# A change to a kernel

A Trainium2 kernel in raw Bass. Each change is traced through the code before it is run; then its result is given, and at the end why.

## The inputs

The reference program's inputs, by name, type and shape:

~~~text
L0_attn_x: float32 [8, 256, 256]
L0_attn_W_Q: float32 [256, 256]
L0_attn_W_K: float32 [128, 256]
L0_attn_W_V: float32 [128, 256]
L0_attn_W_O: float32 [256, 256]
L0_ffn_gate_w: float32 [8, 256]
L0_ffn_router_bias: float32 [8]
L0_ffn_W1: float32 [8, 256, 176]
L0_ffn_W3: float32 [8, 256, 176]
L0_ffn_W2: float32 [8, 176, 256]
L0_ffn_sw1: float32 [352, 256]
L0_ffn_sw3: float32 [352, 256]
L0_ffn_sw2: float32 [256, 352]
L1_attn_W_in: float32 [768, 256]
L1_attn_b_in: float32 [768]
L1_attn_W_out: float32 [256, 256]
L1_attn_b_out: float32 [256]
L1_ffn_w1: float32 [704, 256]
L1_ffn_w2: float32 [704, 256]
L1_ffn_w3: float32 [256, 704]
~~~

## The kernel

This version passes the check below. Parts that the changes do not touch are left out, as marked.

~~~python
from contextlib import ExitStack
import numpy as np
import concourse.bass as bass
from concourse import mybir
F32 = mybir.dt.float32
F32R = mybir.dt.float32r
U32 = mybir.dt.uint32
ALU = mybir.AluOpType
ACT = mybir.ActivationFunctionType
AX = mybir.AxisListType
P = 128
D = 256
KD = D // P
BATCHES = 8
S = 256
NT = S // P
HEADS, KV, G, DH = 16, 8, 2, 16
EXPERTS, INTER, SHARED = 8, 176, 2
GROUPS = SHARED + EXPERTS
HID = GROUPS * INTER
CHUNKS = -(-HID // P)
FFN_HID = 704
FGROUPS = FFN_HID // INTER
FCHUNKS = -(-FFN_HID // P)
PAIR = 2 * INTER
W13 = GROUPS * PAIR + EXPERTS
LN_EPS = 1e-5
NORM_EPS2 = 1e-24
QUANT_EPS = 1e-8
O_QKV = 0
O_WO = O_QKV + KD * (D + 2 * P)
O_W13 = O_WO + KD * D
O_W2 = O_W13 + KD * W13
O_WIN = O_W2 + CHUNKS * D
O_WOUT = O_WIN + KD * 3 * D
WCOLS = O_WOUT + KD * D
PIECES = 8
PW = -(-(WCOLS - O_W13) // PIECES)
WCUTS = [0, O_W13] + [min(O_W13 + PW * (n + 1), WCOLS) for n in range(PIECES)]
TW = KD * FFN_HID
STAGE = max(PW, FCHUNKS * D, TW, O_W13)
SLOTS = 3
SCHED = "00" + "0010110101010110110110" + "1111111" + "1111110110"
ZSTEP = P
ZHALF = 3 * P + 2 * DH
ZCOLS = 2 * ZHALF + DH
def zwindow(head):
    kv = head // G
    return (kv // 4) * ZHALF + DH + ZSTEP * (kv % 4) - DH * (head % 8)
def group_start(gi):
    return gi * PAIR + (EXPERTS if gi else 0)
def build(nc, x, wpack, tern1, tern2, tern3, rbias, b_in, b_out, rope0, rope1, eye, out):
    ctx = ExitStack()
    with ctx:
        def sb(name, cols, dt=F32, where=ctx):
            return where.enter_context(nc.sbuf_tensor(name, [P, cols], dt))
        def sem(name):
            return ctx.enter_context(nc.semaphore(name))
# ... lines 59 to 75 left out
        a_ve = sb("a_ve", NT)
        a_rstd = sb("a_rstd", NT)
        nmax = [sb(f"nmax{i}", NT) for i in range(2)]
        rsum = [sb(f"rsum{i}", NT) for i in range(2)]
        rrec = [sb(f"rrec{i}", NT) for i in range(2)]
        b_st = sb("b_st", NT * 6)
        b_mv = sb("b_mv", NT * 2)
        b_ve = sb("b_ve", NT)
# ... lines 84 to 111 left out
        cT_hi = sb("cT_hi", NT * D, F32R)
        cT_lo = sb("cT_lo", NT * D, F32R)
        pr = [sb(f"pr{i}", NT * S) for i in range(2)]
# ... lines 115 to 122 left out
        hid = sb("hid", HID)
        th = [sb(f"th{i}", INTER) for i in range(2)]
# ... lines 125 to 129 left out
        bank = [ctx.enter_context(nc.psum_tensor(f"bank{i}", [P, 512], F32)) for i in range(8)]
        bS, bPT, bC = bank[0:2], bank[2], bank[3]
        bG, bTB, bY = bank[4:6], bank[6], bank[7]
        bHT = [bTB, bG[1]]
        def v2(t, a):
            return t[:, :].rearrange("p (a n) -> p a n", a=a)
        x_t, xA_t, xB_t, hA_t, hB_t = (v2(t, NT) for t in (xA, xA, xB, hA, hB))
# ... lines 137 to 140 left out
        def W(part, at, k, width, a, b):
            return part[:, at + k * width + a:at + k * width + b]
# ... lines 143 to 150 left out
        a_qkv, a_raw, a_rope, a_zhi, a_zlo, a_sthi, a_stlo = (
            sem(f"a_{n}") for n in ("qkv", "raw", "rope", "zhi", "zlo", "sthi", "stlo"))
        a_stT, a_stev_act, a_stev_dve = sem("a_stT"), sem("a_stev_act"), sem("a_stev_dve")
        a_score, a_nmax, a_exp, a_rrec, a_prob = (sem(f"a_{n}") for n in ("score", "nmax", "exp", "rrec", "prob"))
        a_pps, a_phi, a_plo, a_pv = (sem(f"a_{n}") for n in ("pps", "phi", "plo", "pv"))
        a_chi, a_clo, a_wo, a_xmid = (sem(f"a_{n}") for n in ("chi", "clo", "wo", "xmid"))
        b_chain, b_xcopy, b_mv_r, b_ve_r, b_rstd_r, b_h_r = (sem(f"b_{n}") for n in ("chain", "xcopy", "mv_r", "ve_r", "rstd_r", "h_r"))
        b_hps, b_hhi, b_hlo = sem("b_hps"), sem("b_hhi"), sem("b_hlo")
        b_grp, b_route, b_gate, b_th, b_up, b_silu, b_hid = (sem(f"b_{n}") for n in ("grp", "route", "gate", "th", "up", "silu", "hid"))
        b_tps, b_thi, b_tlo, b_down, b_res1 = (sem(f"b_{n}") for n in ("tps", "thi", "tlo", "down", "res1"))
# ... lines 161 to 163 left out
        def at(b, per, k):
            return b * per + k
        NLN = 3
        NM, NF = NT * GROUPS, NT * FGROUPS
        NG = NM + NF
        TQ, FQ = -(-CHUNKS // 4), -(-FCHUNKS // 4)
        NQ = NT * (TQ + FQ)
        def chunks_of(n_hid, q):
            return [(c, min(P, n_hid - c * P)) for c in range(4 * q, min(4 * q + 4, -(-n_hid // P)))]
        def groups_for(n_hid, q):
            return min(-(-(4 * q + 4) * P // INTER), n_hid // INTER)
        def sets_at(n_hid, slot, lag):
            n, nq = n_hid // INTER, -(-(-(-n_hid // P)) // 4)
            return [(t, q) for t in range(NT) for q in range(nq) if t * n + groups_for(n_hid, q) + lag == slot]
        MLP_SLOTS = NM + 2
        FFN_SLOTS = NF + 2
        LN1_EARLY = GROUPS + 2
        NT_B = (NLN + 1) * NT
        A_SLOTS = 6 + HEADS + 3 + 2
        B_SLOTS = 2 + MLP_SLOTS + 7 + FFN_SLOTS
        PREP_SLOTS = PIECES + 4
        A_BEHIND = a_schedule(B_SLOTS, A_SLOTS)
        def together(first, second, n_first, n_second, behind):
            done = 0
            for i in range(n_first):
                next(first)
                for _ in range(behind[i]):
                    next(second)
                    done += 1
            assert done == n_second and next(first, None) is None and next(second, None) is None
        def program(eng, prepare, stream_a, stream_b):
            together(stream_a(0), prepare(), A_SLOTS, PREP_SLOTS, [1 if i < PREP_SLOTS else 0 for i in range(A_SLOTS)])
            with eng.Fori(0, BATCHES - 1) as b:
                together(stream_b(b), stream_a(b + 1), B_SLOTS, A_SLOTS, A_BEHIND)
            for _ in stream_b(BATCHES - 1):
                pass
        def vview(ps, u):
            a = D + P + u * 4 * DH
            return ps[:, a:a + 4 * DH].rearrange("p (v d) -> p v d", d=DH)
        def zview(z, t, u):
            first, step = 1 + u * (ZHALF // DH), ZSTEP // DH
            return z[:, t * ZCOLS:(t + 1) * ZCOLS].rearrange("p (c d) -> p c d", d=DH)[:, first:first + 3 * step + 1:step, :]
        def stack_dst(j, t):
            dst = qT if j < 2 else kT
            a = 4 * j if j < 2 else 0
            return dst[:, :].rearrange("p (k n) -> p k n", n=S)[:, a:a + 4, t * P:(t + 1) * P]
# ... lines 210 to 233 left out
            def load_x(b):
                sp.wait_ge(b_xcopy, at(b - 1, 1, 1))
                sp.wait_ge(b_h_r, at(b - 1, NLN * NT, NT))
                sp.dma_start(xA_t, x_b[b]).then_inc(x_in, 16)
            def store(b):
                sp.wait_ge(b_fin, at(b, NT, NT))
                sp.dma_start(out_b[b], xB_t).then_inc(xB_free, 16)
# ... lines 241 to 246 left out
        def _(pool):
# ... lines 248 to 255 left out
            def prepare():
                for _ in range(PREP_SLOTS):
                    yield
            def rstd(mv, ve, rs, s_mv, s_ve, s_rs, n_mv, n, t0=0, t1=NT):
                pool.wait_ge(s_mv, n_mv)
                nc.gpsimd.tensor_tensor(ve[:, t0:t1], v2(mv, NT)[:, t0:t1, 1], epst[:, t0:t1], ALU.add).then_inc(s_ve, 1)
                pool.wait_ge(s_ve, n)
                nc.gpsimd.tensor_tensor(rs[:, t0:t1], ve[:, t0:t1], mhalf[:, t0:t1], ALU.pow).then_inc(s_rs, 1)
            def rotate(src, t1, t2, out0, cos, sin, s, at_):
                nc.gpsimd.tensor_tensor(t1, src, cos, ALU.mult)
                nc.gpsimd.tensor_tensor(t2[:, :, 0, :], src[:, :, 1, :], sin, ALU.mult)
                nc.gpsimd.tensor_tensor(t2[:, :, 1, :], src[:, :, 0, :], sin, ALU.mult).then_inc(s, 1)
                pool.wait_ge(s, at_)
                nc.gpsimd.tensor_tensor(out0[:, :, 0, :], t1[:, :, 0, :], t2[:, :, 0, :], ALU.subtract)
                return nc.gpsimd.tensor_tensor(out0[:, :, 1, :], t1[:, :, 1, :], t2[:, :, 1, :], ALU.add)
            def rope_a(b, t):
                pool.wait_ge(a_raw, at(b, NT, t + 1))
                t1 = t1A[:, :].rearrange("p (h e j) -> p h e j", e=2, j=8)
                t2 = t2A[:, :].rearrange("p (h e j) -> p h e j", e=2, j=8)
                cosb = cosr[:, 0, t].rearrange("p h (o j) -> p h o j", o=1).broadcast_to([P, 24, 2, 8])
                rotate(raw.rearrange("p (h e j) -> p h e j", e=2, j=8), t1, t2, t1, cosb, cosr[:, 1, t],
                       a_pool, at(b, NT, t + 1)).then_inc(a_rope, 1)
            def stack_lo(b, t):
                pool.wait_ge(a_sthi, at(b, NT, t + 1))
                nc.gpsimd.tensor_tensor(q4[:, :, 2:4, :], q1, q4[:, :, 0:2, :].bitcast(F32), ALU.subtract)
                nc.gpsimd.tensor_tensor(k4[:, :, 1:4:2, :], k1, k4[:, :, 0:4:2, :].bitcast(F32), ALU.subtract).then_inc(a_stlo, 1)
            def stream_a(b):
                rstd(a_mv, a_ve, a_rstd, a_mv_r, a_ve_r, a_rstd_r, at(b, NT, NT), at(b, 1, 1))
                yield
                yield
                rope_a(b, 0)
                yield
                stack_lo(b, 0)
                pool.wait_ge(a_stlo, at(b, NT, 1))
                rope_a(b, 1)
                yield
                stack_lo(b, 1)
                yield
                yield
                for i in range(HEADS + 3):
                    if 1 <= i <= HEADS:
                        h = i - 1
                        pool.wait_ge(a_rrec, at(b, HEADS, h + 1))
                        nc.gpsimd.tensor_tensor(v2(pr[h % 2], NT), v2(pr[h % 2], NT),
                                                rrec[h % 2][:, :].rearrange("p (t o) -> p t o", o=1).broadcast_to([P, NT, S]),
                                                ALU.mult).then_inc(a_prob, 1)
                    yield
                yield
                yield
            def norm_b(b, n, t):
                k = at(b, NLN * NT, n * NT + t + 1)
                rstd(b_mv, b_ve, b_rstd, b_mv_r, b_ve_r, b_rstd_r, k, k, t, t + 1)
            def rope_b(b, t):
                pool.wait_ge(b_qkvev, at(b, NT, t + 1))
                if t > 0:
                    pool.wait_ge(b_rope, at(b, NT, t))
                t1 = rt1[:, :].rearrange("p (u e j) -> p u e j", u=2, e=2)
                t2 = rt2[:, :].rearrange("p (u e j) -> p u e j", u=2, e=2)
# ... lines 314 to 317 left out
            def key_norm(b, t):
                pool.wait_ge(b_ssm, at(b, NT, t + 1))
                nc.gpsimd.tensor_tensor(krn[:, t:t + 1], ssm[:, t:t + 1], mhalf[:, 0:1], ALU.pow).then_inc(b_krn, 1)
            def stream_b(b):
                for t in range(NT):
# ... lines 323 to 325 left out
                for s in range(MLP_SLOTS):
                    if s < NM:
                        gi = s % GROUPS
                        pool.wait_ge(b_silu, at(b, NM, s + 1))
                        nc.gpsimd.tensor_tensor(hid[:, gi * INTER:(gi + 1) * INTER], th[s % 2][:, :], up[s % 2][:, :],
                                                ALU.mult).then_inc(b_hid, 1)
                    if s == LN1_EARLY:
                        norm_b(b, 1, 0)
# ... lines 334 to 358 left out
        def _(act):
            def prepare():
                for n in range(PREP_SLOTS):
                    if n <= PIECES:
                        a, b = WCUTS[n], WCUTS[n + 1]
                        act.wait_ge(stage_in[n % SLOTS], 16 * (n // SLOTS + 1))
                        nc.scalar.activation(w_hi[:, a:b], stage[n % SLOTS][:, 0:b - a], ACT.Copy).then_inc(split_hi, 1)
                    yield
            def split_h(ps, dst, s_ps, n_ps, s_hi):
                act.wait_ge(s_ps, n_ps)
                nc.scalar.activation(dst, ps, ACT.Copy).then_inc(s_hi, 1)
            def project_a(b, t):
                act.wait_ge(a_qkv, at(b, NT, t + 1))
                for u in range(2):
                    ins = nc.scalar.activation(zview(z_hi, t, u), vview(bS[t], u), ACT.Copy)
                nc.scalar.activation(raw, bS[t][:, 0:384], ACT.Copy).then_inc(a_raw, 1)
            def stack_hi(b, t):
                act.wait_ge(a_rope, at(b, NT, t + 1))
                nc.scalar.activation(q4[:, :, 0:2, :], q1, ACT.Copy)
                nc.scalar.activation(k4[:, :, 0:4:2, :], k1, ACT.Copy).then_inc(a_sthi, 1)
            def stack_copy(b, t):
                for j in range(3):
                    n = 3 * t + j
                    if n % 2 == 0:
                        act.wait_ge(a_stT, at(b, 3 * NT, n + 1))
                        nc.scalar.activation(stack_dst(j, t), v2(bPT, 4), ACT.Copy).then_inc(a_stev_act, 1)
            def stream_a(b):
                yield
                split_h(bPT[:, :], ahT_hi[:, :], a_hps, at(b, 1, 1), a_hhi)
                yield
                project_a(b, 0)
                yield
                stack_hi(b, 0)
                project_a(b, 1)
                yield
                stack_copy(b, 0)
                stack_hi(b, 1)
                yield
                stack_copy(b, 1)
                yield
                for i in range(HEADS + 3):
                    if 2 <= i < HEADS + 2:
                        h = i - 2
                        if h >= 2:
                            act.wait_ge(a_pv, at(b, HEADS, h - 1))
                        split_h(bPT[:, :], pT_hi[h % 2][:, :], a_pps, at(b, HEADS, h + 1), a_phi)
                    if i < HEADS:
                        h = i
                        act.wait_ge(a_nmax, at(b, HEADS, h + 1))
                        for st in range(NT):
                            ins = nc.scalar.activation(pr[h % 2][:, st * S:(st + 1) * S], bS[h % 2][:, st * S:(st + 1) * S], ACT.Exp,
                                                       bias=nmax[h % 2][:, st:st + 1], accum_out=rsum[h % 2][:, st:st + 1])
                        ins.then_inc(a_exp, 1)
                    yield
                split_h(bC[:, :], cT_hi[:, :], a_pv, at(b, HEADS, HEADS), a_chi)
                yield
                yield
            def down(b, m, cols):
                if m >= 2:
                    act.wait_ge(b_down, at(b, NQ, m - 1))
                split_h(bTB[:, 0:cols], hdT_hi[m % 2][:, 0:cols], b_tps, at(b, NQ, m + 1), b_thi)
            def hT_b(b, k):
                t = k % NT
                split_h(bHT[t][:, 0:D], bhT_hi[:, t * D:(t + 1) * D], b_hps, at(b, NT_B, k + 1), b_hhi)
            def stream_b(b):
# ... lines 424 to 430 left out
                for s in range(MLP_SLOTS):
                    if s < NM:
                        gi = s % GROUPS
                        g = bG[s % 2]
                        act.wait_ge(b_grp, at(b, NG, s + 1))
                        if gi == 0:
                            nc.scalar.activation(r_e[:, :], g[:, PAIR:PAIR + EXPERTS], ACT.Exp, scale=-1.0).then_inc(b_route, 1)
                        if s >= 2:
                            act.wait_ge(b_hid, at(b, NG, s - 1))
                        nc.scalar.activation(th[s % 2][:, :], g[:, 0:INTER], ACT.Tanh, scale=0.5)
                        if gi == SHARED:
                            act.wait_ge(b_gate, at(b, NT, s // GROUPS + 1))
                        half = 0.5 if gi < SHARED else gate[:, gi - SHARED:gi - SHARED + 1]
                        nc.scalar.activation(up[s % 2][:, :], g[:, INTER:PAIR], ACT.Copy, scale=half).then_inc(b_th, 1)
                    for t, q in sets_at(HID, s, 0):
                        down(b, t * TQ + q, P * len(chunks_of(HID, q)))
                    if s == LN1_EARLY + 2:
                        hT_b(b, 2)
# ... lines 449 to 460 left out
                for s in range(FFN_SLOTS):
                    if s < NF:
                        act.wait_ge(b_grp, at(b, NG, NM + s + 1))
                        nc.scalar.activation(th[s % 2][:, :], bG[s % 2][:, 0:INTER], ACT.Tanh, scale=0.5).then_inc(b_th, 1)
                    for t, q in sets_at(FFN_HID, s, 0):
                        down(b, NT * TQ + t * FQ + q, P * len(chunks_of(FFN_HID, q)))
                    yield
            program(act, prepare, stream_a, stream_b)
        @block.vector
        def _(dve):
            A_LINKS = NT
            B_LINKS = NLN * NT + NT * 11
            links = {"a": 0, "b": 0}
            chain = {"a": a_chain, "b": b_chain}
            def link(s, b, per, ins):
                links[s] += 1
                ins.then_inc(chain[s], 1)
                dve.wait_ge(chain[s], at(b, per, links[s]))
            def hold():
                nc.vector.memset(fence[:, 0:1], 0.0)
            def lnk(b, ins):
                link("b", b, B_LINKS, ins)
            def prepare():
                for n in range(PIECES + 1):
                    a, b = WCUTS[n], WCUTS[n + 1]
                    dve.wait_ge(split_hi, n + 1)
                    nc.vector.tensor_tensor(w_lo[:, a:b], stage[n % SLOTS][:, 0:b - a], w_hi[:, a:b].bitcast(F32),
                                            ALU.subtract).then_inc(split_lo, 1)
                    yield
                for j, w in enumerate((TW, TW, FCHUNKS * D)):
                    n = PIECES + 1 + j
                    dve.wait_ge(stage_in[n % SLOTS], 16 * (n // SLOTS + 1))
                    nc.vector.tensor_reduce(asum[:, j:j + 1], stage[n % SLOTS][:, 0:w], AX.X, ALU.add,
                                            apply_absolute_value=True).then_inc(abs_sum, 1)
                yield
                dve.wait_ge(abs_total, 1)
                nc.vector.tensor_scalar(thr[:, 0:3], bY[:, 0:3], 1.0 / (FFN_HID * D), QUANT_EPS, ALU.mult, ALU.add).then_inc(quant_chain, 1)
                dve.wait_ge(quant_chain, 1)
                nc.vector.tensor_scalar(thr[:, 3:6], thr[:, 0:3], -0.5, None, ALU.mult).then_inc(quant_chain, 1)
                dve.wait_ge(quant_chain, 2)
                nc.vector.tensor_scalar(thr[:, 0:3], thr[:, 0:3], 0.5, None, ALU.mult).then_inc(quant_chain, 1)
                dve.wait_ge(quant_chain, 3)
                yield
                nq = 3
                for j in range(3):
                    src = stage[(PIECES + 1 + j) % SLOTS]
                    for k in range(KD if j < 2 else 1):
                        w = FFN_HID if j < 2 else FCHUNKS * D
                        s = src[:, k * w:(k + 1) * w]
                        if j < 2:
                            s = s.rearrange("p (g n) -> p g n", n=INTER)
                            d = w12q[:, :].rearrange("p (k g u n) -> p k g u n", k=KD, g=FGROUPS, u=2)[:, k, :, j, :]
                        else:
                            d = w3q[:, :]
                        nc.vector.tensor_scalar(d, s, thr[:, 3 + j:4 + j], None, ALU.is_lt).then_inc(quant_chain, 1)
                        nq += 1
                        dve.wait_ge(quant_chain, nq)
                        nc.vector.scalar_tensor_tensor(out=d, in0=s, scalar=thr[:, j:j + 1], in1=d.bitcast(F32), op0=ALU.is_gt,
                                                       op1=ALU.subtract).then_inc(tern_done, 1)
                yield
            def stats(s, b, per, xt, st, mv, s_mv, t):
                link(s, b, per, nc.vector.bn_stats(st[:, 6 * t:6 * t + 6], xt[:, t, :]))
                hold()
                nc.vector.bn_aggr(mv[:, 2 * t:2 * t + 2], st[:, 6 * t:6 * t + 6]).then_inc(s_mv, 1)
            def normalise(xt, ht, mv, rs, s_rs, n, s_h, t):
                dve.wait_ge(s_rs, n)
                nc.vector.tensor_scalar(ht[:, t, :], xt[:, t, :], mv[:, 2 * t:2 * t + 1], rs[:, t:t + 1],
                                        ALU.subtract, ALU.mult).then_inc(s_h, 1)
            def split_l(ps, hi, dst, s_hi, n_hi, s_lo):
                dve.wait_ge(s_hi, n_hi)
                nc.vector.tensor_tensor(dst, ps, hi.bitcast(F32), ALU.subtract).then_inc(s_lo, 1)
            def project_a(b, t):
                dve.wait_ge(a_raw, at(b, NT, t + 1))
                for u in range(2):
                    ins = nc.vector.tensor_tensor(zview(z_lo, t, u), vview(bS[t], u), zview(z_hi, t, u).bitcast(F32), ALU.subtract)
                ins.then_inc(a_zlo, 1)
            def stack_copy(b, t):
                for j in range(3):
                    n = 3 * t + j
                    if n % 2 == 1:
                        dve.wait_ge(a_stT, at(b, 3 * NT, n + 1))
                        nc.vector.tensor_copy(stack_dst(j, t), v2(bC, 4)).then_inc(a_stev_dve, 1)
            def stream_a(b):
                links["a"] = 0
                dve.wait_ge(x_in, at(b, 16, 16))
                for t in range(NT):
                    stats("a", b, A_LINKS, xA_t, a_st, a_mv, a_mv_r, t)
                for t in range(NT):
                    normalise(xA_t, hA_t, a_mv, a_rstd, a_rstd_r, at(b, 1, 1), a_h_r, t)
                yield
                split_l(bPT[:, :], ahT_hi[:, :], ahT_lo[:, :], a_hhi, at(b, 1, 1), a_hlo)
                yield
                project_a(b, 0)
                yield
                project_a(b, 1)
                yield
                stack_copy(b, 0)
                yield
                stack_copy(b, 1)
                yield
                for i in range(HEADS + 3):
                    if 1 <= i <= HEADS:
                        h = i - 1
                        dve.wait_ge(a_exp, at(b, HEADS, h + 1))
                        nc.vector.reciprocal(rrec[h % 2][:, :], rsum[h % 2][:, :]).then_inc(a_rrec, 1)
                    if i < HEADS:
                        dve.wait_ge(a_score, at(b, HEADS, i + 1))
                        nc.vector.tensor_reduce(nmax[i % 2][:, :], v2(bS[i % 2], NT), AX.X, ALU.max, negate=True).then_inc(a_nmax, 1)
                    if 2 <= i < HEADS + 2:
                        h = i - 2
                        split_l(bPT[:, :], pT_hi[h % 2][:, :], pT_lo[h % 2][:, :], a_phi, at(b, HEADS, h + 1), a_plo)
                    yield
                split_l(bC[:, :], cT_hi[:, :], cT_lo[:, :], a_chi, at(b, 1, 1), a_clo)
                yield
                for t in range(NT):
                    dve.wait_ge(a_wo, at(b, NT, t + 1))
                    nc.vector.tensor_tensor(xA_t[:, t, :], bS[t][:, 0:D], xA_t[:, t, :], ALU.add).then_inc(a_xmid, 1)
                yield
            def route(b, t):
                dve.wait_ge(b_route, at(b, NT, t + 1))
                lnk(b, nc.vector.tensor_scalar(r_sc[:, :], r_e[:, :], 1.0, None, ALU.add))
                lnk(b, nc.vector.reciprocal(r_sc[:, :], r_sc[:, :]))
                lnk(b, nc.vector.tensor_tensor(r_sel[:, :], r_sc[:, :], rb_sb[:, :], ALU.add))
                hold()
                lnk(b, nc.vector.max(r_top[:, :], r_sel[:, :]))
                hold()
                lnk(b, nc.vector.max_index(r_idx[:, :], r_top[:, :], r_sel[:, :]))
                lnk(b, nc.vector.tensor_copy(r_idf[:, :], r_idx[:, :]))
                lnk(b, nc.vector.tensor_scalar(r_m[:, :], iot[:, :], r_idf[:, 0:1], None, ALU.is_equal))
                lnk(b, nc.vector.scalar_tensor_tensor(out=r_m[:, :], in0=iot[:, :], scalar=r_idf[:, 1:2], in1=r_m[:, :],
                                                      op0=ALU.is_equal, op1=ALU.add))
                lnk(b, nc.vector.tensor_tensor_reduce(r_m[:, :], r_m[:, :], r_sc[:, :], 1.0, 0.0, ALU.mult, ALU.add, r_sum[:, 0:1]))
                lnk(b, nc.vector.tensor_scalar(r_sum[:, 1:2], r_sum[:, 0:1], 1e-12, None, ALU.max))
                lnk(b, nc.vector.reciprocal(r_sum[:, 2:3], r_sum[:, 1:2]))
                nc.vector.tensor_scalar(gate[:, :], r_m[:, :], r_sum[:, 2:3], 0.5, ALU.mult, ALU.mult).then_inc(b_gate, 1)
            def down(b, m, cols):
                split_l(bTB[:, 0:cols], hdT_hi[m % 2][:, 0:cols], hdT_lo[m % 2][:, 0:cols], b_thi, at(b, NQ, m + 1), b_tlo)
            def norm_b(b, n, t, x=xB_t):
                k = n * NT + t + 1
                stats("b", b, B_LINKS, x, b_st, b_mv, b_mv_r, t)
                normalise(x, hB_t, b_mv, b_rstd, b_rstd_r, at(b, NLN * NT, k), b_h_r, t)
            def hT_b(b, k):
                t = k % NT
                split_l(bHT[t][:, 0:D], bhT_hi[:, t * D:(t + 1) * D], bhT_lo[:, t * D:(t + 1) * D], b_hhi, at(b, NT_B, k + 1), b_hlo)
            def bias_qkv(b, t):
                dve.wait_ge(b_qkv, at(b, NT, t + 1))
                nc.vector.tensor_tensor(kv[:, t], bG[1][:, 0:D], bin_sb[:, 2 * D:3 * D], ALU.add)
                nc.vector.tensor_tensor(qk_all[:, t], v2(bG[0], 2), bin_sb[:, 0:2 * D].rearrange("p (u n) -> p u n", u=2),
                                        ALU.add).then_inc(b_qkvev, 1)
            def key_square(b, t):
                dve.wait_ge(b_rope, at(b, NT, t + 1))
                nc.vector.tensor_tensor_reduce(sq[:, :], qk_all[:, t, 1, :], qk_all[:, t, 1, :], 1.0, 0.0, ALU.mult, ALU.add,
                                               ssq[:, t:t + 1]).then_inc(b_ssq, 1)
                dve.wait_ge(b_ssq, at(b, NT, t + 1))
                nc.vector.tensor_scalar(ssm[:, t:t + 1], ssq[:, t:t + 1], NORM_EPS2, None, ALU.max).then_inc(b_ssm, 1)
            def key_value(b, t):
                dve.wait_ge(b_krn, at(b, NT, t + 1))
                nc.vector.scalar_tensor_tensor(out=kv[:, t], in0=qk_all[:, t, 1, :], scalar=krn[:, t:t + 1], in1=kv[:, t],
                                               op0=ALU.mult, op1=ALU.mult).then_inc(b_kv, 1)
            def stream_b(b):
                links["b"] = 0
# ... lines 622 to 628 left out
                for s in range(MLP_SLOTS):
                    if s == MLP_SLOTS - 1:
                        bias_qkv(b, 0)
                    if s < NM:
                        dve.wait_ge(b_th, at(b, NG, s + 1))
                        u = th[s % 2][:, :]
                        nc.vector.scalar_tensor_tensor(out=u, in0=u, scalar=1.0, in1=bG[s % 2][:, 0:INTER], op0=ALU.add,
                                                       op1=ALU.mult).then_inc(b_silu, 1)
                        if s % GROUPS == 0:
                            route(b, s // GROUPS)
                    for t, q in sets_at(HID, s, 1):
                        if q == TQ - 1:
                            dve.wait_ge(b_down, at(b, NQ, (t + 1) * TQ))
                            nc.vector.tensor_tensor(xB_t[:, t, :], bY[:, 0:D], xB_t[:, t, :], ALU.add).then_inc(b_res1, 1)
                    for t, q in sets_at(HID, s, 0):
                        down(b, t * TQ + q, P * len(chunks_of(HID, q)))
                    if s == LN1_EARLY:
                        dve.wait_ge(b_res1, at(b, NT, 1))
# ... lines 647 to 663 left out
                for t in range(NT):
                    nc.vector.tensor_tensor(qk_all[:, t, 0, :], bY[:, 0:D], qk_all[:, t, 0, :], ALU.mult).then_inc(b_y, 1)
                yield
                hT_b(b, 4)
# ... lines 668 to 679 left out
                yield
                for s in range(FFN_SLOTS):
                    if s < NF:
                        f = s % FGROUPS
                        dve.wait_ge(b_th, at(b, NG, NM + s + 1))
                        nc.vector.scalar_tensor_tensor(out=hid[:, f * INTER:(f + 1) * INTER], in0=th[s % 2][:, :], scalar=1.0,
                                                       in1=bG[s % 2][:, INTER:PAIR], op0=ALU.add, op1=ALU.mult).then_inc(b_hid, 1)
                    for t, q in sets_at(FFN_HID, s, 1):
                        if q == FQ - 1:
                            dve.wait_ge(b_down, at(b, NQ, NT * TQ + (t + 1) * FQ))
                            nc.vector.scalar_tensor_tensor(out=xB_t[:, t, :], in0=bY[:, 0:D], scalar=0.5, in1=xB_t[:, t, :],
                                                           op0=ALU.mult, op1=ALU.add).then_inc(b_fin, 1)
                    for t, q in sets_at(FFN_HID, s, 0):
                        down(b, NT * TQ + t * FQ + q, P * len(chunks_of(FFN_HID, q)))
                    yield
            nc.vector.memset(z_hi[:, :].bitcast(F32), 0.0).then_inc(zeros_ready, 1)
# ... lines 696 to 700 left out
        def _(pe):
            def prepare():
                for _ in range(PIECES + 2):
                    yield
                pe.wait_ge(abs_sum, 3)
                nc.tensor.matmul(bY[:, 0:3], ones[:, :], asum[:, :], start=True, stop=True).then_inc(abs_total, 1)
                yield
                yield
            def exact(ps, hi, lo, at_, width, a, b_, kn):
                for k in range(kn):
                    nc.tensor.matmul(ps, hi(k), W(w_hi, at_, k, width, a, b_), start=k == 0, stop=False)
                    nc.tensor.matmul(ps, hi(k), W(w_lo, at_, k, width, a, b_), start=False, stop=False)
                    ins = nc.tensor.matmul(ps, lo(k), W(w_hi, at_, k, width, a, b_), start=False, stop=k == kn - 1)
                return ins
            def tr(dst, src, s_done, last):
                ins = nc.tensor.transpose(dst, src, ident[:, :])
                if last:
                    ins.then_inc(s_done, 1)
            def hT(buf, t):
                return lambda k: buf[:, (t * KD + k) * P:(t * KD + k + 1) * P]
# ... lines 721 to 731 left out
            def stream_a(b):
# ... lines 733 to 745 left out
                pe.wait_ge(a_stev_act, at(b, 3, 3))
                pe.wait_ge(a_stev_dve, at(b, 3, 3))
                pe.wait_ge(a_zlo, at(b, NT, NT))
                for i in range(HEADS + 3):
                    if i < HEADS:
                        h = i
                        blk, half = h // 2, h % 2
                        if h >= 2:
                            pe.wait_ge(a_exp, at(b, HEADS, h - 1))
                        for st in range(NT):
                            ins = nc.tensor.matmul(bS[half][:, st * S:(st + 1) * S],
                                                   qT[64 * half:64 * half + 64, blk * S + st * P:blk * S + (st + 1) * P],
                                                   kT[64 * half:64 * half + 64, (blk // 2) * S:(blk // 2 + 1) * S],
                                                   start=True, stop=True)
                        ins.then_inc(a_score, 1)
                    if 2 <= i < HEADS + 2:
                        h = i - 2
                        pe.wait_ge(a_prob, at(b, HEADS, h + 1))
                        if h >= 1:
                            pe.wait_ge(a_plo, at(b, HEADS, h))
                        for tc in range(NT):
                            for st in range(NT):
                                tr(bPT[:, (tc * NT + st) * P:(tc * NT + st + 1) * P],
                                   pr[h % 2][:, st * S + tc * P:st * S + (tc + 1) * P], a_pps, tc == NT - 1 and st == NT - 1)
                    if i >= 3:
                        h = i - 3
                        blk, half = h // 2, h % 2
                        head = ((blk // 2) * 2 + half) * G + blk % 2
                        first, last = h % 8 == 0, h % 8 == 7
                        pe.wait_ge(a_plo, at(b, HEADS, h + 1))
                        dst = bC[:, (h // 8) * S:(h // 8 + 1) * S]
                        for tc in range(NT):
                            a = tc * ZCOLS + zwindow(head)
                            hi = pT_hi[h % 2][:, tc * S:(tc + 1) * S]
                            lo = pT_lo[h % 2][:, tc * S:(tc + 1) * S]
                            nc.tensor.matmul(dst, z_hi[:, a:a + P], hi, start=first and tc == 0, stop=False)
                            nc.tensor.matmul(dst, z_lo[:, a:a + P], hi, start=False, stop=False)
                            ins = nc.tensor.matmul(dst, z_hi[:, a:a + P], lo, start=False, stop=last and tc == NT - 1)
                        ins.then_inc(a_pv, 1)
                    yield
                yield
                pe.wait_ge(a_clo, at(b, 1, 1))
                for t in range(NT):
                    def cT(buf):
                        return lambda k: buf[:, k * S + t * P:k * S + (t + 1) * P]
                    exact(bS[t][:, 0:D], cT(cT_hi), cT(cT_lo), O_WO, D, 0, D, KD).then_inc(a_wo, 1)
                yield
            tb_left = []
            def hT_b(b, k, src, ready, n_ready):
                t = k % NT
                pe.wait_ge(ready, n_ready)
                if t == 0 and k > 0:
                    pe.wait_ge(*tb_left)
                for j in range(KD):
                    tr(bHT[t][:, j * P:(j + 1) * P], src[:, j * P:(j + 1) * P], b_hps, j == KD - 1)
                if t == 0:
                    tb_left[:] = [b_hlo, at(b, NT_B, k + 1)]
            def normed_T(b, n, t, k):
                hT_b(b, k, hB_t[:, t, :], b_h_r, at(b, NLN * NT, n * NT + t + 1))
            def down_T(b, m, q, n_hid, need):
                pe.wait_ge(b_hid, need)
                pe.wait_ge(*tb_left)
                tb_left[:] = [b_tlo, at(b, NQ, m + 1)]
                cs = chunks_of(n_hid, q)
                for i, (c, rows) in enumerate(cs):
                    tr(bTB[0:rows, i * P:(i + 1) * P], hid[:, c * P:c * P + rows], b_tps, i == len(cs) - 1)
            def down_mm(b, m, q, n_hid, ternary):
                cs = chunks_of(n_hid, q)
                n_c = -(-n_hid // P)
                pe.wait_ge(b_tlo, at(b, NQ, m + 1))
                for i, (c, rows) in enumerate(cs):
                    hi = hdT_hi[m % 2][0:rows, i * P:(i + 1) * P]
                    lo = hdT_lo[m % 2][0:rows, i * P:(i + 1) * P]
                    y = bY[:, 0:D]
                    if ternary:
                        w = w3q[0:rows, c * D:(c + 1) * D]
                        nc.tensor.matmul(y, hi, w, start=c == 0, stop=False)
                        ins = nc.tensor.matmul(y, lo, w, start=False, stop=c == n_c - 1)
                    else:
                        wh, wl = (p[0:rows, O_W2 + c * D:O_W2 + (c + 1) * D] for p in (w_hi, w_lo))
                        nc.tensor.matmul(y, hi, wh, start=c == 0, stop=False)
                        nc.tensor.matmul(y, hi, wl, start=False, stop=False)
                        ins = nc.tensor.matmul(y, lo, wh, start=False, stop=c == n_c - 1)
                ins.then_inc(b_down, 1)
            def mlp(b, n_hid, slots, g0, q0, ternary):
                n, nq = n_hid // INTER, -(-(-(-n_hid // P)) // 4)
                for s in range(slots):
                    if s == 1:
                        pe.wait_ge(b_hlo, at(b, NT_B, 8 if ternary else 2))
                    if s < NT * n:
                        t, gi = s // n, s % n
                        if s >= 2:
                            if ternary:
                                pe.wait_ge(b_hid, at(b, NG, g0 + s - 1))
                            else:
                                pe.wait_ge(b_silu, at(b, NM, s - 1))
                        dst = bG[s % 2]
                        if ternary:
# ... lines 844 to 851 left out
                        ins.then_inc(b_grp, 1)
                    if not ternary and s == slots - 1:
                        project_b(b, 0)
                    for t, q in sets_at(n_hid, s, 1):
                        if q == 0 and t > 0:
                            pe.wait_ge(b_fin if ternary else b_res1, at(b, NT, t))
                        down_mm(b, q0 + t * nq + q, q, n_hid, ternary)
                    for t, q in sets_at(n_hid, s, 0):
                        down_T(b, q0 + t * nq + q, q, n_hid, at(b, NG, g0 + t * n + groups_for(n_hid, q)))
                    if not ternary and s == LN1_EARLY + 2:
                        normed_T(b, 1, 0, 2)
                    yield
            def project_b(b, t):
                pe.wait_ge(b_hlo, at(b, NT_B, 3 + t))
                if t == 0:
                    pe.wait_ge(b_silu, at(b, NM, NM))
                else:
                    pe.wait_ge(b_qkvev, at(b, NT, t))
                exact(bG[0][:, :], hT(bhT_hi, t), hT(bhT_lo, t), O_WIN, 3 * D, 0, 2 * D, KD)
                exact(bG[1][:, 0:D], hT(bhT_hi, t), hT(bhT_lo, t), O_WIN, 3 * D, 2 * D, 3 * D, KD).then_inc(b_qkv, 1)
            def key_sum(b, t):
                pe.wait_ge(b_kv, at(b, NT, t + 1))
                return nc.tensor.matmul(bY[:, 0:D], ones[:, :], kv[:, t], start=t == 0, stop=t == NT - 1)
# ... lines 875 to 906 left out
def a_schedule(n_b, n_a):
    behind = [int(c) for c in SCHED]
    assert len(behind) == n_b and sum(behind) == n_a, (len(behind), n_b, sum(behind), n_a)
    return behind
def fold(w):
    rows, cols = w.shape
    n = -(-rows // P)
    full = np.zeros((n * P, cols), w.dtype)
    full[:rows] = w
    return full.reshape(n, P, cols).transpose(1, 0, 2).reshape(P, n * cols)
# ... lines 917 to 935 left out
def channel_order():
    return np.concatenate([np.arange(0, D // 2, 2), np.arange(1, D // 2, 2), np.arange(D // 2, D)])
# ... lines 938 to 950 left out
def kernel(**inputs):
# ... lines 952 to 970 left out
    args = [nc.dram_tensor(f"in_{n}", a.shape, mybir.dt.from_np(a.dtype), kind="ExternalInput").ap()
            for n, a in arrays.items()]
    out = nc.dram_tensor("out_y", (BATCHES, S, D), F32, kind="ExternalOutput").ap()
# ... lines 974 to 977 left out
~~~

## The check

Each version is built for the chip and then run in the instruction-level simulator with its race detector on. The run must end, and the outputs must be finite and agree with the reference within bounds. A version can fail by a data race, a semaphore race, a deadlock, NaN or inf, wrong values, a read of memory that it has not written, or a refusal by the build. The simulator fills memory that was never written with NaN and refuses most reads of bytes that still belong to an earlier tile.

## Change 1, to the kernel above

~~~diff
--- before.py
+++ after.py
@@ -40,13 +40,18 @@
 TW = KD * FFN_HID
 STAGE = max(PW, FCHUNKS * D, TW, O_W13)
 SLOTS = 3
-SCHED = "00" + "0010110101010110110110" + "1111111" + "1111110110"
+T_LAG, W_LAG = 1, 3
+FT_LAG, FW_LAG = 0, 2
+S_LAG, P_LAG = 2, 3
+SCHED = "00001011010101011011011011111111111111110000"
 ZSTEP = P
 ZHALF = 3 * P + 2 * DH
 ZCOLS = 2 * ZHALF + DH
 def zwindow(head):
     kv = head // G
     return (kv // 4) * ZHALF + DH + ZSTEP * (kv % 4) - DH * (head % 8)
+def head_of(h):
+    return ((h // 4) * 2 + h % 2) * G + (h // 2) % G
 def group_start(gi):
     return gi * PAIR + (EXPERTS if gi else 0)
 def build(nc, x, wpack, tern1, tern2, tern3, rbias, b_in, b_out, rope0, rope1, eye, out):
@@ -76,8 +81,7 @@
         a_ve = sb("a_ve", NT)
         a_rstd = sb("a_rstd", NT)
         nmax = [sb(f"nmax{i}", NT) for i in range(2)]
-        rsum = [sb(f"rsum{i}", NT) for i in range(2)]
-        rrec = [sb(f"rrec{i}", NT) for i in range(2)]
+        rsum = sb("rsum", NT * HEADS)
         b_st = sb("b_st", NT * 6)
         b_mv = sb("b_mv", NT * 2)
         b_ve = sb("b_ve", NT)
@@ -151,7 +155,7 @@
         a_qkv, a_raw, a_rope, a_zhi, a_zlo, a_sthi, a_stlo = (
             sem(f"a_{n}") for n in ("qkv", "raw", "rope", "zhi", "zlo", "sthi", "stlo"))
         a_stT, a_stev_act, a_stev_dve = sem("a_stT"), sem("a_stev_act"), sem("a_stev_dve")
-        a_score, a_nmax, a_exp, a_rrec, a_prob = (sem(f"a_{n}") for n in ("score", "nmax", "exp", "rrec", "prob"))
+        a_score, a_nmax, a_exp, a_rrec, a_rT, a_rcopy, a_ctx = (sem(f"a_{n}") for n in ("score", "nmax", "exp", "rrec", "rT", "rcopy", "ctx"))
         a_pps, a_phi, a_plo, a_pv = (sem(f"a_{n}") for n in ("pps", "phi", "plo", "pv"))
         a_chi, a_clo, a_wo, a_xmid = (sem(f"a_{n}") for n in ("chi", "clo", "wo", "xmid"))
         b_chain, b_xcopy, b_mv_r, b_ve_r, b_rstd_r, b_h_r = (sem(f"b_{n}") for n in ("chain", "xcopy", "mv_r", "ve_r", "rstd_r", "h_r"))
@@ -175,11 +179,11 @@
         def sets_at(n_hid, slot, lag):
             n, nq = n_hid // INTER, -(-(-(-n_hid // P)) // 4)
             return [(t, q) for t in range(NT) for q in range(nq) if t * n + groups_for(n_hid, q) + lag == slot]
-        MLP_SLOTS = NM + 2
-        FFN_SLOTS = NF + 2
-        LN1_EARLY = GROUPS + 2
+        MLP_SLOTS = NM + W_LAG + 1
+        FFN_SLOTS = NF + FW_LAG + 1
+        LN1_EARLY = GROUPS + W_LAG + 1
         NT_B = (NLN + 1) * NT
-        A_SLOTS = 6 + HEADS + 3 + 2
+        A_SLOTS = 6 + HEADS + P_LAG + 3
         B_SLOTS = 2 + MLP_SLOTS + 7 + FFN_SLOTS
         PREP_SLOTS = PIECES + 4
         A_BEHIND = a_schedule(B_SLOTS, A_SLOTS)
@@ -292,16 +296,8 @@
                 stack_lo(b, 1)
                 yield
                 yield
-                for i in range(HEADS + 3):
-                    if 1 <= i <= HEADS:
-                        h = i - 1
-                        pool.wait_ge(a_rrec, at(b, HEADS, h + 1))
-                        nc.gpsimd.tensor_tensor(v2(pr[h % 2], NT), v2(pr[h % 2], NT),
-                                                rrec[h % 2][:, :].rearrange("p (t o) -> p t o", o=1).broadcast_to([P, NT, S]),
-                                                ALU.mult).then_inc(a_prob, 1)
-                    yield
-                yield
-                yield
+                for _ in range(HEADS + P_LAG + 3):
+                    yield
             def norm_b(b, n, t):
                 k = at(b, NLN * NT, n * NT + t + 1)
                 rstd(b_mv, b_ve, b_rstd, b_mv_r, b_ve_r, b_rstd_r, k, k, t, t + 1)
@@ -396,9 +392,9 @@
                 yield
                 stack_copy(b, 1)
                 yield
-                for i in range(HEADS + 3):
-                    if 2 <= i < HEADS + 2:
-                        h = i - 2
+                for i in range(HEADS + P_LAG):
+                    if S_LAG <= i < HEADS + S_LAG:
+                        h = i - S_LAG
                         if h >= 2:
                             act.wait_ge(a_pv, at(b, HEADS, h - 1))
                         split_h(bPT[:, :], pT_hi[h % 2][:, :], a_pps, at(b, HEADS, h + 1), a_phi)
@@ -407,10 +403,12 @@
                         act.wait_ge(a_nmax, at(b, HEADS, h + 1))
                         for st in range(NT):
                             ins = nc.scalar.activation(pr[h % 2][:, st * S:(st + 1) * S], bS[h % 2][:, st * S:(st + 1) * S], ACT.Exp,
-                                                       bias=nmax[h % 2][:, st:st + 1], accum_out=rsum[h % 2][:, st:st + 1])
+                                                       bias=nmax[h % 2][:, st:st + 1], accum_out=rsum[:, st * HEADS + head_of(h):st * HEADS + head_of(h) + 1])
                         ins.then_inc(a_exp, 1)
                     yield
-                split_h(bC[:, :], cT_hi[:, :], a_pv, at(b, HEADS, HEADS), a_chi)
+                split_h(bPT[:, :], pr[1][:, :], a_rT, at(b, 1, 1), a_rcopy)
+                yield
+                split_h(pr[0][:, :], cT_hi[:, :], a_ctx, at(b, 1, 1), a_chi)
                 yield
                 yield
             def down(b, m, cols):
@@ -442,7 +440,7 @@
                             act.wait_ge(b_gate, at(b, NT, s // GROUPS + 1))
                         half = 0.5 if gi < SHARED else gate[:, gi - SHARED:gi - SHARED + 1]
                         nc.scalar.activation(up[s % 2][:, :], g[:, INTER:PAIR], ACT.Copy, scale=half).then_inc(b_th, 1)
-                    for t, q in sets_at(HID, s, 0):
+                    for t, q in sets_at(HID, s, T_LAG):
                         down(b, t * TQ + q, P * len(chunks_of(HID, q)))
                     if s == LN1_EARLY + 2:
                         hT_b(b, 2)
@@ -462,7 +460,7 @@
                     if s < NF:
                         act.wait_ge(b_grp, at(b, NG, NM + s + 1))
                         nc.scalar.activation(th[s % 2][:, :], bG[s % 2][:, 0:INTER], ACT.Tanh, scale=0.5).then_inc(b_th, 1)
-                    for t, q in sets_at(FFN_HID, s, 0):
+                    for t, q in sets_at(FFN_HID, s, FT_LAG):
                         down(b, NT * TQ + t * FQ + q, P * len(chunks_of(FFN_HID, q)))
                     yield
             program(act, prepare, stream_a, stream_b)
@@ -558,19 +556,23 @@
                 yield
                 stack_copy(b, 1)
                 yield
-                for i in range(HEADS + 3):
-                    if 1 <= i <= HEADS:
-                        h = i - 1
-                        dve.wait_ge(a_exp, at(b, HEADS, h + 1))
-                        nc.vector.reciprocal(rrec[h % 2][:, :], rsum[h % 2][:, :]).then_inc(a_rrec, 1)
+                for i in range(HEADS + P_LAG):
                     if i < HEADS:
                         dve.wait_ge(a_score, at(b, HEADS, i + 1))
                         nc.vector.tensor_reduce(nmax[i % 2][:, :], v2(bS[i % 2], NT), AX.X, ALU.max, negate=True).then_inc(a_nmax, 1)
-                    if 2 <= i < HEADS + 2:
-                        h = i - 2
+                    if S_LAG <= i < HEADS + S_LAG:
+                        h = i - S_LAG
                         split_l(bPT[:, :], pT_hi[h % 2][:, :], pT_lo[h % 2][:, :], a_phi, at(b, HEADS, h + 1), a_plo)
-                    yield
-                split_l(bC[:, :], cT_hi[:, :], cT_lo[:, :], a_chi, at(b, 1, 1), a_clo)
+                    if i == HEADS:
+                        dve.wait_ge(a_exp, at(b, HEADS, HEADS))
+                        nc.vector.reciprocal(pr[0][:, :].rearrange("p (h d) -> p h d", d=DH),
+                                             rsum[:, :].rearrange("p (h o) -> p h o", o=1).broadcast_to([P, NT * HEADS, DH])).then_inc(a_rrec, 1)
+                    yield
+                dve.wait_ge(a_rcopy, at(b, 1, 1))
+                dve.wait_ge(a_pv, at(b, HEADS, HEADS))
+                nc.vector.tensor_tensor(pr[0][:, :], bC[:, :], pr[1][:, :], ALU.mult).then_inc(a_ctx, 1)
+                yield
+                split_l(pr[0][:, :], cT_hi[:, :], cT_lo[:, :], a_chi, at(b, 1, 1), a_clo)
                 yield
                 for t in range(NT):
                     dve.wait_ge(a_wo, at(b, NT, t + 1))
@@ -636,11 +638,11 @@
                                                        op1=ALU.mult).then_inc(b_silu, 1)
                         if s % GROUPS == 0:
                             route(b, s // GROUPS)
-                    for t, q in sets_at(HID, s, 1):
+                    for t, q in sets_at(HID, s, W_LAG):
                         if q == TQ - 1:
                             dve.wait_ge(b_down, at(b, NQ, (t + 1) * TQ))
                             nc.vector.tensor_tensor(xB_t[:, t, :], bY[:, 0:D], xB_t[:, t, :], ALU.add).then_inc(b_res1, 1)
-                    for t, q in sets_at(HID, s, 0):
+                    for t, q in sets_at(HID, s, T_LAG):
                         down(b, t * TQ + q, P * len(chunks_of(HID, q)))
                     if s == LN1_EARLY:
                         dve.wait_ge(b_res1, at(b, NT, 1))
@@ -680,16 +682,15 @@
                 yield
                 for s in range(FFN_SLOTS):
                     if s < NF:
-                        f = s % FGROUPS
                         dve.wait_ge(b_th, at(b, NG, NM + s + 1))
-                        nc.vector.scalar_tensor_tensor(out=hid[:, f * INTER:(f + 1) * INTER], in0=th[s % 2][:, :], scalar=1.0,
+                        nc.vector.scalar_tensor_tensor(out=hid[:, s * INTER:(s + 1) * INTER], in0=th[s % 2][:, :], scalar=1.0,
                                                        in1=bG[s % 2][:, INTER:PAIR], op0=ALU.add, op1=ALU.mult).then_inc(b_hid, 1)
-                    for t, q in sets_at(FFN_HID, s, 1):
+                    for t, q in sets_at(FFN_HID, s, FW_LAG):
                         if q == FQ - 1:
                             dve.wait_ge(b_down, at(b, NQ, NT * TQ + (t + 1) * FQ))
                             nc.vector.scalar_tensor_tensor(out=xB_t[:, t, :], in0=bY[:, 0:D], scalar=0.5, in1=xB_t[:, t, :],
                                                            op0=ALU.mult, op1=ALU.add).then_inc(b_fin, 1)
-                    for t, q in sets_at(FFN_HID, s, 0):
+                    for t, q in sets_at(FFN_HID, s, FT_LAG):
                         down(b, NT * TQ + t * FQ + q, P * len(chunks_of(FFN_HID, q)))
                     yield
             nc.vector.memset(z_hi[:, :].bitcast(F32), 0.0).then_inc(zeros_ready, 1)
@@ -746,7 +747,7 @@
                 pe.wait_ge(a_stev_act, at(b, 3, 3))
                 pe.wait_ge(a_stev_dve, at(b, 3, 3))
                 pe.wait_ge(a_zlo, at(b, NT, NT))
-                for i in range(HEADS + 3):
+                for i in range(HEADS + P_LAG):
                     if i < HEADS:
                         h = i
                         blk, half = h // 2, h % 2
@@ -758,24 +759,28 @@
                                                    kT[64 * half:64 * half + 64, (blk // 2) * S:(blk // 2 + 1) * S],
                                                    start=True, stop=True)
                         ins.then_inc(a_score, 1)
-                    if 2 <= i < HEADS + 2:
-                        h = i - 2
-                        pe.wait_ge(a_prob, at(b, HEADS, h + 1))
+                    if S_LAG <= i < HEADS + S_LAG:
+                        h = i - S_LAG
+                        pe.wait_ge(a_exp, at(b, HEADS, h + 1))
                         if h >= 1:
                             pe.wait_ge(a_plo, at(b, HEADS, h))
                         for tc in range(NT):
                             for st in range(NT):
                                 tr(bPT[:, (tc * NT + st) * P:(tc * NT + st + 1) * P],
                                    pr[h % 2][:, st * S + tc * P:st * S + (tc + 1) * P], a_pps, tc == NT - 1 and st == NT - 1)
-                    if i >= 3:
-                        h = i - 3
-                        blk, half = h // 2, h % 2
-                        head = ((blk // 2) * 2 + half) * G + blk % 2
+                    if i >= P_LAG:
+                        h = i - P_LAG
                         first, last = h % 8 == 0, h % 8 == 7
                         pe.wait_ge(a_plo, at(b, HEADS, h + 1))
+                        if h == HEADS - 1:
+                            pe.wait_ge(a_rrec, at(b, 1, 1))
+                            for u in range(2):
+                                for t in range(NT):
+                                    tr(bPT[:, (u * NT + t) * P:(u * NT + t + 1) * P],
+                                       pr[0][:, t * D + u * P:t * D + (u + 1) * P], a_rT, u == 1 and t == NT - 1)
                         dst = bC[:, (h // 8) * S:(h // 8 + 1) * S]
                         for tc in range(NT):
-                            a = tc * ZCOLS + zwindow(head)
+                            a = tc * ZCOLS + zwindow(head_of(h))
                             hi = pT_hi[h % 2][:, tc * S:(tc + 1) * S]
                             lo = pT_lo[h % 2][:, tc * S:(tc + 1) * S]
                             nc.tensor.matmul(dst, z_hi[:, a:a + P], hi, start=first and tc == 0, stop=False)
@@ -783,6 +788,7 @@
                             ins = nc.tensor.matmul(dst, z_hi[:, a:a + P], lo, start=False, stop=last and tc == NT - 1)
                         ins.then_inc(a_pv, 1)
                     yield
+                yield
                 yield
                 pe.wait_ge(a_clo, at(b, 1, 1))
                 for t in range(NT):
@@ -802,13 +808,13 @@
                     tb_left[:] = [b_hlo, at(b, NT_B, k + 1)]
             def normed_T(b, n, t, k):
                 hT_b(b, k, hB_t[:, t, :], b_h_r, at(b, NLN * NT, n * NT + t + 1))
-            def down_T(b, m, q, n_hid, need):
+            def down_T(b, m, q, n_hid, need, first=0):
                 pe.wait_ge(b_hid, need)
                 pe.wait_ge(*tb_left)
                 tb_left[:] = [b_tlo, at(b, NQ, m + 1)]
                 cs = chunks_of(n_hid, q)
                 for i, (c, rows) in enumerate(cs):
-                    tr(bTB[0:rows, i * P:(i + 1) * P], hid[:, c * P:c * P + rows], b_tps, i == len(cs) - 1)
+                    tr(bTB[0:rows, i * P:(i + 1) * P], hid[:, first + c * P:first + c * P + rows], b_tps, i == len(cs) - 1)
             def down_mm(b, m, q, n_hid, ternary):
                 cs = chunks_of(n_hid, q)
                 n_c = -(-n_hid // P)
@@ -852,12 +858,13 @@
                         ins.then_inc(b_grp, 1)
                     if not ternary and s == slots - 1:
                         project_b(b, 0)
-                    for t, q in sets_at(n_hid, s, 1):
+                    for t, q in sets_at(n_hid, s, FW_LAG if ternary else W_LAG):
                         if q == 0 and t > 0:
                             pe.wait_ge(b_fin if ternary else b_res1, at(b, NT, t))
                         down_mm(b, q0 + t * nq + q, q, n_hid, ternary)
-                    for t, q in sets_at(n_hid, s, 0):
-                        down_T(b, q0 + t * nq + q, q, n_hid, at(b, NG, g0 + t * n + groups_for(n_hid, q)))
+                    for t, q in sets_at(n_hid, s, FT_LAG if ternary else T_LAG):
+                        down_T(b, q0 + t * nq + q, q, n_hid, at(b, NG, g0 + t * n + groups_for(n_hid, q)),
+                               t * n_hid if ternary else 0)
                     if not ternary and s == LN1_EARLY + 2:
                         normed_T(b, 1, 0, 2)
                     yield
~~~

### Trace

**Step 1. Hunks in order.**
- Constants: lag names, a new `SCHED`, and `head_of`.
- `rsum` becomes one `[P, 32]` tile; `rrec` is dropped.
- Semaphores: `a_prob` goes; `a_rT`, `a_rcopy`, `a_ctx` come.
- `MLP_SLOTS`, `FFN_SLOTS`, `LN1_EARLY`, `A_SLOTS` grow.
- Pool: the probability multiply goes, only yields remain.
- ACT: `accum_out` goes to a `rsum` column; the tail copies `bPT` to `pr[1]`, then `pr[0]` to `cT_hi`. `down` lags use names.
- DVE: one reciprocal into `pr[0]`, then `bC * pr[1]` into `pr[0]`, then the split. The FFN writes `hid` at `s * INTER`.
- PE: transposes wait `a_exp`; reciprocals are transposed into `bPT` before head 15's matmuls; one more yield; `down_T` takes `first`.

Partly left out: kernel, mlp, pack_weights, rope_b, rope_tables, stacks, stream_a, stream_b. Those lines are not guessed at.

**Step 2. Slot counts.** `NM` = 20 and `NF` = 8. `MLP_SLOTS` = 24, `FFN_SLOTS` = 11, so `B_SLOTS` = 2+24+7+11 = 44. `A_SLOTS` = 6+16+3+3 = 28. The string splits as 00001011 01010101 10110110 11111111 11111111 0000: 44 characters, 3+4+5+16 = 28 ones. The assert holds. Yields in `stream_a`: Pool 6+22; ACT 6+19+3; DVE 6+19+3; the printed PE part 19+3. These agree.

**Step 3. Removed waits: is `nmax` now overwritten early?** DVE formerly waited `a_exp` for head i-1 before writing `nmax[i % 2]`. Now only `a_score` at i+1 stands before it. PE issues score h only after `pe.wait_ge(a_exp, at(b, HEADS, h - 1))`, so score i implies exps of heads 0 to i-2 are complete. Head i-2 was the last reader of `nmax[i % 2]`. For i=5: `a_score` 6 implies `a_exp` 4, heads 0 to 3, and head 3 used `nmax[1]`. At i = 0 and 1 of a later batch, DVE already waited `a_exp` 16. Order survives through PE.

**Step 4. `pr` through the loop.** PE transposes head h at i=h+2 after `a_exp` h+1. ACT at that i first runs `split_h`, which waits `a_pps` h+1, then writes `pr[i % 2]`. At i=2, head 0's transposes are complete before exp 2 overwrites `pr[0]`. At i=10, `a_pps` 9 protects `pr[0]` likewise. No cycle forms: score i needs exp i-2, split i-2 needs transposes issued at i, and `a_pv` asked by ACT is h-1, whose matmuls PE issues at step i-1. `pT_lo` has no own `a_pv` wait, but `a_phi` follows ACT's.

**Step 5. Does the reciprocal overwrite live `pr[0]`?** At i=16 DVE first splits head 14, waiting `a_phi` 15, hence `a_pps` 15; head 14 is the last even head. It then waits `a_exp` 16, so all 32 `rsum` columns exist: `head_of` maps h=0..3 to 0,2,1,3 and so on, a permutation of 0 to 15. Both sides of the instruction are `[128, 32, 16]`, 512 columns. The next batch's exps write `rsum` only after `a_nmax`, which DVE issues after this reciprocal and its tail.

**Step 6. Transposing the sums.** At i=18 PE has `a_plo` 16, meaning ACT and DVE finished with `bPT` for head 15, then `a_rrec`. DVE issues `a_rrec` at i=16, before it needs anything from i=18, so no deadlock. Layout: `pr[0]` column is t*256 + head*16 + d. The transposed block u,t lands at u*256 + t*128, rows head%8 *16 + d. `bC` has half h//8 and row 16*(head%8) from `zwindow`; heads 0 to 7 are exactly h 0 to 7. Query columns also run t*128. Scale and context line up, and normalising after the value product is algebraically equal. The sums are at least about 1, because the maximum is subtracted, so no division by zero.

**Step 7. Tail hand-over.** ACT copies `bPT` to `pr[1]` after `a_rT`; `pr[1]`'s last reader, head 15's transposes, ended before `a_pps` 16, which ACT waited. DVE waits `a_rcopy` and `a_pv` 16, then writes `pr[0]`. PE's reads of `pr[0]` ended before `a_rT`, so before `a_rcopy`. The operands are one PSUM input and one SBUF input; the Trainium skill's PSUM page allows at most one PSUM tensor input for VectorE. ACT reads `pr[0]` after `a_ctx`; DVE's own reread follows `a_chi`, which stands after `a_ctx`, so the same-engine read-after-write has a semaphore. Slots: DVE 25 needs ACT 25, ACT 26 needs DVE 25, DVE 26 needs ACT 26, PE 27 needs DVE 26. All run forward. PE's writes to `bS` follow `a_exp` 16.

**Step 8. Next batch's reuse.** Exp 0 writes `pr[0]` after `a_nmax`, and DVE waits `a_wo` between the tail and that; `a_wo` implies `a_clo`. ACT's own read of `pr[0]` ended before `a_chi`. `pr[1]`'s reader signalled `a_ctx`. Nothing is left open there.

**Step 9. MLP lags.** `groups_for` gives 3, 6, 9, 10. Transposes fall in slots 4, 7, 10, 11 and 14, 17, 20, 21; matmuls in 6, 9, 12, 13 and 16, 19, 22, 23, all under 24. Two transposed sets are outstanding at slot 11 (m=2, 3); ACT's wait `b_down` m-1 = 2 requires m=1 finished, at slot 9. Could tile 1 overwrite `hid` early? Group 0 is rewritten at s=10, q0 was transposed at slot 4; group 8 at s=18, q3 at slot 11. Pool's `b_silu` depends on `b_grp` of a later PE matmul, and the tensor-engine page says matmuls complete in program order. The overwrite is ordered.

**Step 10. `bY` and the early norm.** Tile 0's last matmul and residual are at slot 13; `LN1_EARLY` = 14. Tile 1's first matmul, slot 16, waits `b_res1` 1. Early `normed_T` at slot 16 uses `bTB` between m=4 (slot 14) and m=5 (slot 17), guarded both ways by `tb_left`. At slot 23 PE runs `project_b` before the last `down_mm`, and DVE runs `bias_qkv` before waiting `b_down`: same order. The matching DVE `hT_b` is left out.

**Step 11. FFN.** Transposes at 3, 4, 7, 8; matmuls at 5, 6, 9, 10, under 11. `hid` extends to 8*176 = 1408 of 1760 columns; tile 1 reads from 704, where s=4 writes 4*176 = 704. `b_fin` for tile 0 comes at slot 6, before slot 9. Next batch's Pool writes follow DVE's `b_thi` 12, so transposes are done. Consistent.

**Step 12. Space.** By tensor sizes alone, `rsum` less the removals comes to 96 bytes per partition; the total cannot be formed. Two more semaphores are added.

**Step 13. Weighing.** No printed line gives a fault. The riskiest new access is the reciprocal into `pr[0]`; DVE's preceding split, waiting `a_phi` 15, closes it. The lost `nmax` guard is closed by PE's `a_exp` wait before each score from head 2 on, and for heads 0 and 1 of a later batch by DVE's own wait for `a_exp` 16. Residual risk sits in the left-out lines and the unformed space total. The forecast is a pass.

Verdict before the run: it passes the check (chance of passing: 88 in 100).

### Result

The version passed the check.

## Why change 1 passed

A near version was refused by the build:

~~~text
AssertionError: matmul: the stationary operand (lhsT) lowers to [[32, 128], [1, 8], [0, 16]], which must be a [K, M] pattern with exactly one free dimension (got 3 dims including the partition dim); slice or rearrange lhsT so its free dims merge (the compiler back end: "RHS AP can only have one free dimension")
  line 200, in program: together(stream_a(0), prepare(), A_SLOTS, PREP_SLOTS, [1 if i < PREP_SLOTS else 0 for i in range(A_SLOTS)])
  line 194, in together: next(first)
  line 780, in stream_a: tr(bPT[:, (u * NT + t) * P:(u * NT + t + 1) * P], r.broadcast_to([P, 8, DH]), a_rT,
  line 717, in tr: ins = nc.tensor.transpose(dst, src, ident[:, :])
~~~

From that version to this one:

~~~diff
--- before.py
+++ after.py
@@ -83,5 +83,4 @@
         nmax = [sb(f"nmax{i}", NT) for i in range(2)]
         rsum = sb("rsum", NT * HEADS)
-        rrec = sb("rrec", NT * HEADS)
         b_st = sb("b_st", NT * 6)
         b_mv = sb("b_mv", NT * 2)
@@ -567,5 +566,6 @@
                     if i == HEADS:
                         dve.wait_ge(a_exp, at(b, HEADS, HEADS))
-                        nc.vector.reciprocal(rrec[:, :], rsum[:, :]).then_inc(a_rrec, 1)
+                        nc.vector.reciprocal(pr[0][:, :].rearrange("p (h d) -> p h d", d=DH),
+                                             rsum[:, :].rearrange("p (h o) -> p h o", o=1).broadcast_to([P, NT * HEADS, DH])).then_inc(a_rrec, 1)
                     yield
                 dve.wait_ge(a_rcopy, at(b, 1, 1))
@@ -777,7 +777,6 @@
                             for u in range(2):
                                 for t in range(NT):
-                                    r = rrec[:, t * HEADS + u * 8:t * HEADS + u * 8 + 8].rearrange("p (h o) -> p h o", o=1)
-                                    tr(bPT[:, (u * NT + t) * P:(u * NT + t + 1) * P], r.broadcast_to([P, 8, DH]), a_rT,
-                                       u == 1 and t == NT - 1)
+                                    tr(bPT[:, (u * NT + t) * P:(u * NT + t + 1) * P],
+                                       pr[0][:, t * D + u * P:t * D + (u + 1) * P], a_rT, u == 1 and t == NT - 1)
                         dst = bC[:, (h // 8) * S:(h // 8 + 1) * S]
                         for tc in range(NT):
~~~

The place where the change could most easily break is how the row-sum reciprocals reach TensorE. Normalising after the value product needs each head's reciprocal repeated over its 16 channels and turned to channels by queries, so it passes through `tr`, where it is the stationary operand.

The near version gave that operand as a view, `r.broadcast_to([P, 8, DH])`. The message prints what it lowers to, `[[32, 128], [1, 8], [0, 16]]`: two free dims, with a step of 0 that cannot merge with the step of 1. The rule comes from the message: the stationary operand takes exactly one free dimension.

In this version VectorE does the repeating. `nc.vector.reciprocal(pr[0][:, :].rearrange("p (h d) -> p h d", d=DH),` writes 32 × 16 = 512 real columns, and PE reads `pr[0][:, t * D + u * P:t * D + (u + 1) * P]`, 128 adjacent columns with one free dim. The broadcast stays on the VectorE input, which the build accepted.

Reusing `pr[0]` is safe because DVE has already waited `a_phi` 15. That implies `a_pps` 15, so head 14, the last even head, has been transposed.

The trace in hindsight. Steps 5 to 7 decided it: 512 columns on both sides, `pr[0]` free after `a_pps` 15, and the hand-over `a_rrec`, `a_rT`, `a_rcopy`, `a_ctx`, `a_chi`, `a_clo`. Recounted, 44 slots, 28 ones and the transposes in slots 4, 7, 10, 11 hold.

Step 6 checked where each transposed block lands but not whether its source is a legal stationary pattern, the one risk that the near version's run exposes. The simulator's pass settles the doubts kept in steps 10 and 13 about left-out lines and space for this check; no run on the chip is shown.

To carry over. When a change feeds a broadcast or rearranged view to a matmul or transpose, write out the stationary operand's lowered pattern and check that its free dims merge into one; if not, slice or rearrange the view until they do, as the message says, or have an engine first write the repeated values to SBUF, into bytes whose last readers have finished.
